# A change to a kernel

A Trainium2 kernel in raw Bass. Each change is traced through the code before it is run; then its result is given, and at the end why.

## The kernel

This version passes the check below. Parts that the changes do not touch are left out, as marked.

~~~python
import concourse.bass as bass
from concourse import mybir
from contextlib import ExitStack
def kernel_body(
    nc: bass.Bass,
    x: bass.AP,
    src: bass.AP,
    dst: bass.AP,
    edge_attr: bass.AP,
    edge_type: bass.AP,
    edge_weight: bass.AP,
    W1n: bass.AP,
    b1n: bass.AP,
    W2n: bass.AP,
    b2n: bass.AP,
    W1e: bass.AP,
    b1e: bass.AP,
    W2e: bass.AP,
    b2e: bass.AP,
    res_w: bass.AP,
    dp_scale: bass.AP,
    gamma: bass.AP,
# ... lines 23 to 27 left out
):
# ... lines 29 to 31 left out
    ALU = mybir.AluOpType
    ACT = mybir.ActivationFunctionType
    AX = mybir.AxisListType
    P = 128
    N, F = x.shape
    E, DE = edge_attr.shape
    R, B = w_comp.shape
    H = W1n.shape[1]
    SLOPE, EPS = 0.1, 1e-5
    assert F == 64 and H == P and DE * 4 == P and B == 4 and 2 * F == P
    NB = -(-N // P)
    LAST_ROWS = N - (NB - 1) * P
    PAIRS = NB // 2
    assert NB == 2 * PAIRS and PAIRS % 2 == 1
    J = 4
    ST = P * J
    FULL = E // ST
    TAIL_P = (E - FULL * ST) // J
    assert TAIL_P * J == E - FULL * ST and 0 < TAIL_P < P
    GROUP = 5
    BODY = 2 * GROUP
    BODIES = FULL // BODY
    assert FULL == BODY * BODIES
    TILES = FULL + 1
    AHEAD = 5
    assert BODY % AHEAD == 0
    CH = 7
    CHUNKS = NB // CH
    assert CH * CHUNKS == NB and CH * F <= 512
    RC = FULL // P
    R_REST = FULL - RC * P
    node_table = nc.dram_tensor("node_table", (NB * P, F), f32, kind="Internal").ap()
    rel_table = nc.dram_tensor("rel_table", (NB * P * R, F), f32, kind="Internal").ap()
    def grouped(a):
        return a[0 : FULL * ST].rearrange("(g s p j) -> g p s j", s=GROUP, p=P, j=J)
    def rest(a):
        return a[FULL * ST : E].rearrange("(p j) -> p j", j=J)
# ... lines 69 to 72 left out
    with ctx:
        def sb(name, shape, dt=f32):
            return ctx.enter_context(nc.sbuf_tensor(name, shape, dt))
        def pb(name, shape, dt=f32):
            return ctx.enter_context(nc.psum_tensor(name, shape, dt))
        def sem(name):
            return ctx.enter_context(nc.semaphore(name))
        x_sb = sb("x_sb", [P, NB, F])
        acc = sb("acc", [P, 2, (NB + 1) * P])
# ... lines 82 to 93 left out
        )
        assert at_w + 2 * CH * F <= NB * F - P
        DST, SRC, TYPE, WEIGHT = range(4)
        RCH = RC + 2
        raw_lists = acc[:, 1, 0 : 4 * RCH * ST].rearrange("p (n c e) -> p n c e", n=4, c=RCH)
        int_lists = acc[:, 1, 0 : 3 * RCH * ST].bitcast(i32).rearrange("p (n c e) -> p n c e", n=3, c=RCH)
        src_turned = acc[:, 1, 4 * RCH * ST : 4 * RCH * ST + TILES * J].bitcast(i32).rearrange("p (t j) -> p t j", j=J)
        rel_rows = acc[:, 1, 0 : CH * R * F].rearrange("p (b q) -> p b q", b=CH)
        fresh = acc[:, 1, CH * R * F : CH * (R + 1) * F].rearrange("p (b f) -> p b f", b=CH)
        rows = sb("rows", [P, BODY, J, F])
        attr = sb("attr", [P, 2, GROUP, J * DE])
        src_ix = sb("src_ix", [P, BODY, J], i32)
        rel = sb("rel", [P, TILES + 1, J])
        row_ix = sb("row_ix", [P, TILES, J], i32)
        enorm = sb("enorm", [P, TILES, J])
        x_pair = rows[:, 0, :, :].rearrange("p (k b) f -> p k (b f)", k=2)
        attrT = sb("attrT", [P, P])
        node_xT = [attrT[:], rows[:, 1, 0:2, :].rearrange("p j f -> p (j f)")]
        low = sb("low", [P, 2, 2 * P])
        hid = sb("hid", [P, 2, 2 * P])
        ident = sb("ident", [P, P])
        iota_i = work_i[:, NB * F - P : NB * F]
# ... lines 116 to 141 left out
        rel_w = sb("rel_w", [F, R, F])
        xT = sb("xT", [F, 2, P])
# ... lines 144 to 161 left out
        ps_o = [pb(f"ps_o{k}", [P, 512]) for k in range(2)]
        ps_agg0 = pb("ps_agg0", [P, 512])
        ps_agg1 = pb("ps_agg1", [P, 512])
        ps_x = pb("ps_x", [P, 512])
        ps_fin = pb("ps_fin", [P, 512])
        iota_ps = ps_x[:, 2 * P : 3 * P]
        ps_xT = ps_T[:, P : 2 * P]
        sums = [[ps_agg0, ps_agg1], [ps_agg0, ps_agg1, ps_o[0], ps_o[1], ps_z]]
        ps_span = [ps_agg0, ps_agg1]
        centred = ps_fin[:, 0 : CH * F].rearrange("p (b f) -> p b f", f=F)
        inv_std = ps_fin[:, CH * F : CH * F + CH]
        node_z = [ps_z, ps_x]
        node_psT = [ps_T, ps_agg0]
        list_banks = [ps_o[0], ps_o[1], ps_z, ps_fin]
        s_node_const = sem("s_node_const")
        s_edge_const = sem("s_edge_const")
        s_x_first = sem("s_x_first")
        s_x = sem("s_x")
        s_x_rest = sem("s_x_rest")
        s_lists = sem("s_lists")
        s_pads = sem("s_pads")
        lists_cast = sem("lists_cast")
        list_turned = sem("list_turned")
# ... lines 185 to 191 left out
        rel_made = sem("rel_made")
        rel_staged = sem("rel_staged")
# ... lines 194 to 231 left out
        added = [sem(f"added{l}") for l in range(2)]
# ... lines 233 to 241 left out
        block_copied = [sem(f"block_copied{l}") for l in range(2)]
        block_turned = [sem(f"block_turned{l}") for l in range(2)]
        chunk_zeroed = sem("chunk_zeroed")
        block = ctx.enter_context(nc.Block())
        def tile_of(i, u):
            return i * BODY + u
        def slot_of(u):
            return u % BODY
        def half_of(u):
            return (u % BODY) // GROUP
        def uses(i, u):
            return i + (u // BODY) + 1
        def next_chunk(engine, done, limit, k, work_on):
            engine.reg_load(limit, final[0:1, bass.ds(k, 1)])
            with engine.If(engine.snap(done) < engine.snap(limit)):
                work_on(engine.snap(done, min_val=0, max_val=CHUNKS - 2))
                engine.reg_add(done, done, 1)
        def remaining_chunks(engine, done, limit, work_on):
            engine.reg_load(limit, final[0:1, BODIES : BODIES + 1])
            with engine.While(lambda: engine.snap(done) < engine.snap(limit)):
                work_on(engine.snap(done, min_val=0, max_val=CHUNKS - 2))
                engine.reg_add(done, done, 1)
            work_on(CHUNKS - 1)
        def along_partitions(a):
            return a.rearrange("(p o) -> p o", o=1)
        def to_all(a, n):
            return a.rearrange("(o f) -> o f", o=1).to_broadcast([P, n])
        NODE_CONSTS = (
# ... lines 270 to 278 left out
        EDGE_CONSTS = tuple(
# ... lines 280 to 285 left out
            (b1e_c[F:P, :], along_partitions(b1e)),
            (gamma_r[:], to_all(gamma, F)),
            (beta_r[:], to_all(beta, F)),
            (hbias_r[:], to_all(h_bias, F)),
            (basis[:], rel_basis.rearrange("b i o -> i b o")),
            (wcomp_r[:].rearrange("p r b -> p (r b)"), to_all(w_comp.rearrange("r b -> (r b)"), R * B)),
        )
        ZERO_CUT = (NB + 1) * P // 2
        NORM_AFTER = 2
        FIRST = 4
        CUT = 28
        NODE_STORES = PAIRS // 2 + 1
        ALL_GATHERS = 16 * J
        LAST_TAKEN = ((127, 126, 125, TAIL_P), (120, 100, 96, TAIL_P))
        @block.sync
        def _(sp):
            x_main = x[0 : (NB - 1) * P, :].rearrange("(b p) f -> p b f", p=P)
            sp.dma_start(x_sb[:, 0:FIRST, :], x_main[:, 0:FIRST, :]).then_inc(s_x_first, 16)
            sp.dma_start(x_sb[:, FIRST:CUT, :], x_main[:, FIRST:CUT, :]).then_inc(s_x, 16)
            sp.wait_ge(s_zero, 4)
            sp.dma_start(x_sb[:, CUT : NB - 1, :], x_main[:, CUT:, :]).then_inc(s_x_rest, 16)
            sp.dma_start(x_sb[0:LAST_ROWS, NB - 1, :], x[(NB - 1) * P : N, :]).then_inc(s_x_rest, 16)
            def load_list(n, a):
                o = raw_lists if n == WEIGHT else int_lists
                sp.dma_start(
                    o[:, n, 0:RC, :], a[0 : RC * P * ST].rearrange("(c p e) -> p c e", c=RC, p=P)
                ).then_inc(s_lists, 16)
                sp.dma_start(
                    o[0:R_REST, n, RC, :], a[RC * P * ST : FULL * ST].rearrange("(p e) -> p e", e=ST)
                ).then_inc(s_lists, 16)
                sp.dma_start(
                    o[0:1, n, RC + 1, 0 : TAIL_P * J], a[FULL * ST : E].rearrange("(o e) -> o e", o=1)
                ).then_inc(s_lists, 16)
            def load_attr(h, g):
                sp.dma_start(attr[:, h, :, :], attr_groups[g]).then_inc(attr_loaded[h], 16)
            def load_attr_tail():
                sp.dma_start(attr[0:TAIL_P, 0, 0, :], attr_rest).then_inc(attr_loaded[0], 16)
            done, limit = (sp.alloc_register(f"sp_{n}") for n in ("done", "limit"))
            rel_chunks = rel_table.rearrange("(c b p r) f -> c p b (r f)", c=CHUNKS, p=P, r=R)
            out_chunks = out[0 : (CHUNKS - 1) * CH * P, :].rearrange("(c b p) f -> c p b f", b=CH, p=P)
            def store_rel(c):
                parts = [(b, b + 1) for b in range(CH)] if isinstance(c, int) else [(0, CH)]
                for lo, hi in parts:
                    sp.wait_ge(rel_staged, c * CH + hi)
                    sp.sem_inc(loads_begun, 1)
                    sp.dma_start(rel_chunks[c][:, lo:hi, :], rel_rows[:, lo:hi, :]).then_inc(table2_ready, 16)
            def store_out(c):
                sp.wait_ge(normed[1], c + 1)
                if isinstance(c, int):
                    lo, hi = c * CH, NB - 1
                    sp.dma_start(
                        out[lo * P : hi * P, :].rearrange("(b p) f -> p b f", p=P), x_sb[:, lo:hi, :]
                    ).then_inc(s_out, 16)
                    sp.dma_start(out[hi * P : N, :], x_sb[0:LAST_ROWS, hi, :]).then_inc(s_out, 16)
                    return
                sp.dma_start(out_chunks[c], x_sb[:, bass.ds(c * CH, CH), :]).then_inc(s_out, 16)
            def layer0_loads():
                sp.reg_mov(done, 0)
                with sp.Fori(0, BODIES - 1) as i:
                    for h in range(2):
                        sp.wait_ge(transposed, i * BODY + (h + 1) * GROUP)
                        load_attr(h, i * 2 + (2 + h))
                    next_chunk(sp, done, limit, i, store_rel)
                sp.wait_ge(transposed, (BODIES - 1) * BODY + GROUP)
                load_attr_tail()
            def layer1_stores():
                sp.reg_mov(done, 0)
                with sp.Fori(0, BODIES - 1) as i:
                    sp.wait_ge(added[1], i * BODY + (BODY + 1))
                    next_chunk(sp, done, limit, i + 1, store_out)
            for o, a in EDGE_CONSTS:
# ... lines 357 to 365 left out
            with sp.Fori(0, PAIRS // 2) as i:
                sp.wait_ge(node_out, i * 2 + 2)
                sp.dma_start(table_v[i], xt_all[:, bass.ds(i * 4, 4), :]).then_inc(table_ready, 16)
            sp.wait_ge(node_out, PAIRS)
            sp.dma_start(
# ... lines 371 to 378 left out
            sp.wait_ge(s_out, 16 * (CHUNKS + 1))
        @block.gpsimd
        def _(pool):
            nc.gpsimd.memset(W1n_d[:], 0.0).then_inc(s_zero, 1)
            nc.gpsimd.memset(W1e_d[:], 0.0).then_inc(s_zero, 1)
            nc.gpsimd.memset(W2e_d[:], 0.0).then_inc(s_zero, 1)
            nc.gpsimd.memset(x_sb[:, NB - 1, :], 0.0).then_inc(s_zero, 1)
            nc.gpsimd.memset(ident[:], 0.0).then_inc(s_pool, 1)
            nc.gpsimd.iota(iota_i, pattern=[[1, P]], base=0, channel_multiplier=0).then_inc(s_pool, 1)
            nc.gpsimd.memset(zero_c[:], 0.0).then_inc(s_pool, 1)
            pool.wait_ge(s_pool, 3)
            nc.gpsimd.affine_select(
                out=ident[:], in_=ident[:], compare_op=ALU.not_equal, fill=1.0, base=0,
                pattern=[[-1, P]], channel_multiplier=1,
            ).then_inc(s_pool, 1)
            nc.gpsimd.memset(ones_3[:], 1.0).then_inc(s_pool, 1)
            nc.gpsimd.memset(rel[:, FULL:, :], -1.0).then_inc(s_pads, 1)
            nc.gpsimd.memset(enorm[:, FULL:, :], 0.0).then_inc(s_pads, 1)
            nc.gpsimd.memset(src_turned[:, FULL:, :], 0).then_inc(s_pads, 1)
            nc.gpsimd.memset(row_ix[:, FULL:, :], 0).then_inc(s_pads, 1)
            def stage(q, k):
                nc.gpsimd.tensor_copy(
                    x_pair[:, k, :], x_sb[:, bass.ds(q * 2, 2), :].rearrange("p b f -> p (b f)")
                ).then_inc(node_staged, 1)
            def stage_pairs(first, end):
                with pool.Fori(first // 2, end // 2) as i:
                    for k in range(2):
                        pool.wait_ge(node_T, i * 2 + (k - 1))
                        stage(i * 2 + k, k)
# ... lines 408 to 415 left out
            stage(PAIRS - 1, 0)
            nc.gpsimd.memset(acc[0:F, 0, 0:ZERO_CUT], 0.0).then_inc(s_pool, 1)
            def gather(l, t):
                table = (node_table, rel_table)[l]
                if l == 1:
                    lists = row_ix
                else:
                    lists = src_ix if t < BODY else src_turned
                if l == 0 and t == 0:
                    pool.wait_ge(src_first, 16 * 2)
                if l == 0 and t == BODY:
                    pool.wait_ge(list_taken, 5)
                if t >= BODY:
                    pool.wait_ge((msg_ready, tile_done)[l], t + 1 - BODY)
                taken = (P,) * J if t < FULL else LAST_TAKEN[l]
                for j in range(J):
                    nc.gpsimd.indirect_dma_start(
                        rows[0 : taken[j], slot_of(t), j, :], None, table,
                        bass.IndirectOffsetOnAxis(ap=lists[0 : taken[j], t, j : j + 1], axis=0),
                    ).then_inc(gathered[l][slot_of(t)], 16)
            for l in range(2):
                ready, count = ((table_ready, 16 * NODE_STORES), (table2_ready, 16 * (CHUNKS - 1 + CH)))[l]
                pool.wait_ge(ready, count)
                if l == 1:
                    pool.wait_ge(row_taken, 4)
                for t in range(TILES):
                    gather(l, t)
        @block.scalar
        def _(act):
            act.wait_ge(s_zero, 4)
# ... lines 446 to 450 left out
            def node_copy(q, k):
                act.wait_ge(node_T, q + 1)
                nc.scalar.copy(node_xT[k], node_psT[k][:, 0:P]).then_inc(node_copied, 1)
            def node_lower(q, k):
                act.wait_ge(node_mm1, q + 1)
                nc.scalar.activation(
                    low[:, k, :], node_z[k][:, 0 : 2 * P], ACT.Identity, bias=b1n_low[:], scale=SLOPE
                ).then_inc(node_low, 1)
# ... lines 459 to 471 left out
            def edge_copy(i, u):
                act.wait_ge(transposed, tile_of(i, u) + 1)
                nc.scalar.copy(attrT[:], ps_T[:, 0:P]).then_inc(attr_copied, 1)
            def edge_lower(i, u):
                act.wait_ge(mm1_done, tile_of(i, u) + 1)
                nc.scalar.activation(
                    low[:, 0, :], ps_z[:, 0 : 2 * P], ACT.Identity, bias=b1e_low[:], scale=SLOPE
                ).then_inc(low_ready, 1)
            def step(i, u, last=TILES):
                if last is None or i * BODY + u + 2 < TILES:
                    edge_lower(i, u + 2)
                if last is None or i * BODY + u + 3 < TILES:
                    edge_copy(i, u + 3)
            copied, rooted, limit = (act.alloc_register(f"act_{n}") for n in ("copied", "rooted", "limit"))
            tabled = act.alloc_register("act_tabled")
            def root(count):
                act.wait_ge(var_ready, count)
                nc.scalar.activation(var, var, ACT.Sqrt).then_inc(std_ready, 1)
            def copy_blocks(l, c, tiles):
                if isinstance(c, int):
                    return
                act.wait_ge(added[l], tiles + 1)
                for b in range(CH):
                    act.wait_ge(block_turned[l], c * CH + (b + 1))
                    nodes = bass.ds(c * (CH * P) + b * P, P)
                    nc.scalar.copy(
                        hid[0:F, 1, (b % 2) * P : (b % 2 + 1) * P], acc[0:F, 0, nodes]
                    ).then_inc(block_copied[l], 1)
            def copy0(c, tiles):
                copy_blocks(0, c, tiles)
                if isinstance(c, int):
                    act.wait_ge(block_turned[0], c * CH + (CH + 2))
                else:
                    act.wait_ge(block_copied[0], c * CH + CH)
                nc.scalar.activation(root_ahead[:], zero_c[:], ACT.Sqrt).then_inc(root_tables, 1)
                n = (CH + isinstance(c, int)) * P
                nc.scalar.copy(
                    acc[0:F, 0, bass.ds(c * (CH * P), n)], zero_c[0:F, :].to_broadcast([F, n])
                ).then_inc(chunk_zeroed, 1)
            def roots0(c):
                for norm in range(2):
                    root(c * 2 + (norm + 1))
            def finish1(c, tiles):
                copy_blocks(1, c, tiles)
                root(c + (2 * CHUNKS + 1))
            def rel_copies(c):
                act.wait_ge(normed[0], c + 1)
                nc.scalar.copy(x_sb[:, bass.ds(c * CH, CH), :], fresh).then_inc(x_kept, 1)
                act.wait_ge(table2_ready, c * 16)
                act.sem_inc(copies_begun, 1)
                def turned(b):
                    act.wait_ge(x_turned, c * CH + (b + 1))
                    nc.scalar.copy(xT[:, b % 2, :], ps_xT[0:F, :]).then_inc(xT_ready, 1)
                turned(0)
                for b in range(CH):
                    if b + 1 < CH:
                        turned(b + 1)
                    act.wait_ge(rel_made, c * CH + (b + 1))
                    nc.scalar.copy(rel_rows[:, b, :], ps_fin[:, :]).then_inc(rel_staged, 1)
            def finish0(c):
                copy0(c, TILES)
                roots0(c)
                rel_copies(c)
            act.wait_ge(s_pads, 4)
            for n, o in ((SRC, src_turned), (WEIGHT, enorm)):
                for c, bank in enumerate(list_banks):
                    act.wait_ge(list_turned, n * 4 + c + 1)
                    t = min(P, FULL - c * P)
                    turned = bank[:, :].rearrange("p (j t) -> p t j", j=J)
                    nc.scalar.copy(o[:, c * P : c * P + t, :], turned[:, 0:t, :]).then_inc(list_taken, 1)
                nc.scalar.copy(o[0:TAIL_P, FULL, :], turned[0:TAIL_P, t, :]).then_inc(list_taken, 1)
            act.reg_mov(tabled, 0)
            act.reg_mov(copied, 0)
            act.reg_mov(rooted, 0)
            act.wait_ge(s_control, 1)
            edge_copy(0, 0)
            edge_lower(0, 0)
            edge_copy(0, 1)
            edge_lower(0, 1)
            edge_copy(0, 2)
            with act.Fori(0, BODIES - 1) as i:
                for u in range(BODY):
                    step(i, u, None)
                    if u == NORM_AFTER:
                        next_chunk(act, rooted, limit, i, roots0)
                next_chunk(act, tabled, limit, i, rel_copies)
                next_chunk(act, copied, limit, i + 1, lambda c: copy0(c, i * BODY + BODY))
            for u in range(BODY + 1):
                step(BODIES - 1, u)
                if u == NORM_AFTER:
                    next_chunk(act, rooted, limit, BODIES - 1, roots0)
            next_chunk(act, tabled, limit, BODIES - 1, rel_copies)
            remaining_chunks(act, copied, limit, finish0)
            act.reg_mov(copied, 0)
            with act.Fori(0, BODIES - 1) as i:
                next_chunk(act, copied, limit, i + 1, lambda c: finish1(c, i * BODY + BODY))
            remaining_chunks(act, copied, limit, lambda c: finish1(c, TILES))
        @block.vector
        def _(dve):
            steps = [0]
            def link(ins):
                steps[0] += 1
                ins.then_inc(s_dve, 1)
                dve.wait_ge(s_dve, steps[0])
# ... lines 576 to 579 left out
            def node_hidden(q, k):
                dve.wait_ge(node_low, q + 1)
                nc.vector.scalar_tensor_tensor(
                    hid[:, k, :], node_z[k][:, 0 : 2 * P], b1n_c[:], low[:, k, :], ALU.add, ALU.max
                ).then_inc(node_hid, 1)
            def node_store(q, k):
                dve.wait_ge(node_mm2, q + 1)
                nc.vector.tensor_tensor(
                    xt_all[:, bass.ds(q * 2, 2), :],
                    ps_o[k][:, 0 : 2 * F].rearrange("p (b f) -> p b f", b=2),
                    b2n_r[:].rearrange("p (o f) -> p o f", o=1).to_broadcast([P, 2, F]),
                    ALU.add,
                ).then_inc(node_out, 1)
# ... lines 593 to 625 left out
            nc.vector.tensor_copy(
                raw_lists[0:1, whole, RC + 1, 0 : TAIL_P * J], int_lists[0:1, whole, RC + 1, 0 : TAIL_P * J]
            ).then_inc(lists_cast, 1)
            dve.wait_ge(table_ready, 16 * NODE_STORES)
            dve.wait_ge(s_bcast, 1)
            nc.vector.tensor_copy(iota_ps, iota_f[:])
            nc.vector.tensor_scalar(shifts[:], iota_f[:, 0 : NB + 1], float(P), None, ALU.mult)
            nc.vector.tensor_copy(control[:, :, 0], ps_span[1][0:1, 0:TILES])
            nc.vector.tensor_copy(control[:, :, 1], ps_span[0][0:1, 0:TILES])
            link(nc.vector.tensor_copy(base[:], ps_span[0][:, 0:TILES]))
            def relative(o, turned, t, n):
                rows_p = o.shape[0]
                return nc.vector.tensor_tensor(
                    o, turned,
                    base[0:rows_p, t : t + n].rearrange("p (t o) -> p t o", o=1).to_broadcast([rows_p, n, J]),
                    ALU.subtract,
                )
            dve.wait_ge(s_pads, 4)
            for c, bank in enumerate(list_banks):
                dve.wait_ge(list_turned, c + 1)
                n = min(P, FULL - c * P)
                turned = bank[:, :].rearrange("p (j t) -> p t j", j=J)
                link(relative(rel[:, c * P : c * P + n, :], turned[:, 0:n, :], c * P, n))
                if n == P:
                    dve.sem_inc(rel_taken, 1)
            link(relative(rel[0:TAIL_P, FULL : FULL + 1, :], turned[0:TAIL_P, n : n + 1, :], FULL, 1))
            dve.sem_inc(rel_taken, 1)
            def row_of(o, sources, types):
                return nc.vector.scalar_tensor_tensor(o, sources, float(R), types, ALU.mult, ALU.add)
            for c, bank in enumerate(list_banks):
                dve.wait_ge(list_turned, TYPE * 4 + c + 1)
                n = min(P, FULL - c * P)
                dve.wait_ge(list_taken, c + 1 if n == P else 5)
                tiles = slice(c * P, c * P + n)
                turned = bank[:, :].rearrange("p (j t) -> p t j", j=J)
                link(row_of(row_ix[:, tiles, :], src_turned[:, tiles, :], turned[:, 0:n, :]))
                if n == P:
                    dve.sem_inc(row_taken, 1)
# ... lines 664 to 700 left out
            def span_of(i, u):
                dve.reg_load(
                    [further[u % 2], window[u % 2]],
                    control[0:1, bass.ds(tile_of(i, u), 1), :].rearrange("p o v -> p (o v)"),
                )
            def rel_of(s):
                return rel[:, bass.ds(s, 1), :].rearrange("p o j -> p (o j)")
            def one_hot(o, r):
                return nc.vector.tensor_tensor(
                    o,
                    iota_ps.rearrange("p (o n) -> p o n", o=1).to_broadcast([P, J, P]),
                    r.rearrange("p (j o) -> p j o", o=1).to_broadcast([P, J, P]),
                    ALU.is_equal,
                )
            def add_window(first, bank):
                a = acc[0:F, 0, bass.ds(first, P)]
                return nc.vector.tensor_tensor(a, a, bank[0:F, 0:P], ALU.add)
            def window_of(ring):
                return dve.snap(window[ring], min_val=0, max_val=NB * P)
            def add_sums(l, i, u, bank, last=False):
                if last or l == 1:
                    dve.wait_ge(added[l], tile_of(i, u) + 1)
                dve.wait_ge(scattered[l], tile_of(i, u) + 1)
                add_window(window_of(u % 2), bank).then_inc(added[l], 1)
            def extras(l, i, u):
                s, ring = tile_of(i, u), u % 2
                with dve.While(lambda: dve.snap(further[ring]) > 0):
                    dve.wait_ge(added[l], s + 2)
                    dve.reg_add(x_done, x_done, 1)
                    moved = rel[:, TILES, :]
# ... lines 731 to 745 left out
            def weighted_hot(o, r, s):
                weights = enorm[:, bass.ds(s, 1), :].rearrange("p o j -> p (o j)")
                for j in range(J):
                    last = nc.vector.tensor_scalar(
                        o[:, j, :], iota_ps, r[:, j : j + 1], weights[:, j : j + 1], ALU.is_equal, ALU.mult)
                return last
            def main_one_hot(i, u):
                if u > 0 or not (isinstance(i, int) and i == 0):
                    dve.wait_ge(added[0], tile_of(i, u))
                one_hot(onehot[:, u % 2, :, :], rel_of(tile_of(i, u)))
            def edge_hidden(i, u):
                dve.wait_ge(low_ready, tile_of(i, u) + 1)
                nc.vector.scalar_tensor_tensor(
                    hid[:, 0, :], ps_z[:, 0 : 2 * P], b1e_c[:], low[:, 0, :], ALU.add, ALU.max
                ).then_inc(hid_ready, 1)
            def message(i, u):
                dve.wait_ge(gathered[0][slot_of(u)], uses(i, u) * ALL_GATHERS)
                dve.wait_ge(mm2_done, tile_of(i, u) + 1)
                nc.vector.tensor_tensor(
                    msg[:, u % 2, :, :].rearrange("p j f -> p (j f)"),
                    ps_o[u % 2][:, 0 : J * F],
                    rows[:, slot_of(u), :, :].rearrange("p j f -> p (j f)"),
                    ALU.mult,
                ).then_inc(msg_ready, 1)
            def prepare0(i, u):
                span_of(i, u)
                main_one_hot(i, u)
                message(i, u)
            def step0(i, u, last=None):
                if last is None or u + 1 <= last:
                    prepare0(i, u + 1)
                if last is None or u + 2 <= last:
                    edge_hidden(i, u + 2)
                add_sums(0, i, u, sums[0][u % 2], last is not None and u == last)
                extras(0, i, u)
# ... lines 781 to 786 left out
            STEPS0, STEPS1 = 18, 9
            def over_features(ap):
                return ap.rearrange("p (b o) -> p b o", o=1).to_broadcast([P, CH, F])
            def over_blocks(ap):
                return ap.rearrange("p (o f) -> p o f", o=1).to_broadcast([P, CH, F])
            def in_chunk(c, l):
                taken = [0]
                def link_c(ins):
                    taken[0] += 1
                    ins.then_inc(chunk_steps, 1)
                    first = c * STEPS0 if l == 0 else c * STEPS1 + CHUNKS * STEPS0
                    dve.wait_ge(chunk_steps, first + taken[0])
                return link_c, taken
            def layer_norm(link_c, count, target, kept=None):
                link_c(nc.vector.tensor_reduce(mean, centred, axis=AX.X, op=ALU.add))
                link_c(nc.vector.tensor_scalar(mean, mean, 1.0 / F, None, ALU.mult))
                link_c(nc.vector.tensor_tensor(deviation, centred, over_features(mean), ALU.subtract))
                link_c(nc.vector.tensor_tensor(squares, deviation, deviation, ALU.mult))
                link_c(nc.vector.tensor_reduce(var, squares, axis=AX.X, op=ALU.add))
                nc.vector.tensor_scalar(var, var, 1.0 / F, EPS, ALU.mult, ALU.add).then_inc(var_ready, 1)
                dve.wait_ge(std_ready, count)
                link_c(nc.vector.reciprocal(inv_std, var))
                if kept is not None:
                    dve.wait_ge(x_turned, kept * CH)
                    dve.sem_inc(norms_begun, 1)
                    dve.wait_ge(x_kept, kept)
                    dve.sem_inc(norms_begun, 1)
                return nc.vector.tensor_tensor(target, deviation, over_features(inv_std), ALU.mult)
            def finish0(c):
                link_c, taken = in_chunk(c, 0)
                x_c = x_sb[:, bass.ds(c * CH, CH), :]
                dve.wait_ge(block_turned[0], c * CH + (CH + 2))
                link_c(nc.vector.scalar_tensor_tensor(
                    centred, ps_fin[:, 0 : CH * F].rearrange("p (b f) -> p b f", f=F), scale_c[:], x_c,
                    ALU.mult, ALU.add))
                link_c(layer_norm(link_c, c * 2 + 1, centred))
                link_c(nc.vector.tensor_tensor(centred, centred, over_blocks(gamma_r[:]), ALU.mult))
                link_c(nc.vector.tensor_tensor(centred, centred, over_blocks(beta_r[:]), ALU.add))
                link_c(nc.vector.tensor_tensor(centred, centred, x_c, ALU.add))
                link_c(layer_norm(link_c, c * 2 + 2, fresh, c))
                assert taken[0] == STEPS0, taken
                dve.sem_inc(fin_read[0], 1)
                dve.sem_inc(normed[0], 1)
            def finish1(c):
                link_c, taken = in_chunk(c, 1)
                dve.wait_ge(x_kept, CHUNKS)
                dve.wait_ge(block_turned[1], c * CH + (CH + 2))
                link_c(nc.vector.tensor_tensor(
                    centred, ps_fin[:, 0 : CH * F].rearrange("p (b f) -> p b f", f=F), over_blocks(hbias_r[:]), ALU.add))
                x_c = x_sb[:, bass.ds(c * CH, CH), :]
                link_c(nc.vector.scalar_tensor_tensor(centred, centred, 0.0, x_c, ALU.max, ALU.add))
                link_c(layer_norm(link_c, c + (2 * CHUNKS + 1), x_c))
                dve.sem_inc(fin_read[1], 1)
                dve.sem_inc(normed[1], 1)
                assert taken[0] == STEPS1, taken
            dve.reg_mov(done, 0)
            dve.reg_mov(x_done, 0)
# ... lines 844 to 846 left out
            with dve.Fori(0, BODIES - 1) as i:
                for u in range(BODY):
                    step0(i, u)
                    if u == NORM_AFTER:
                        next_chunk(dve, done, limit, i, finish0)
            for u in range(BODY + 1):
                step0(BODIES - 1, u, last=BODY)
# ... lines 854 to 856 left out
            def prepare1(i, u):
                s = tile_of(i, u)
                weighted_hot(onehot[:, u % AHEAD, :, :], rel_of(s), s).then_inc(hot_ready, 1)
            def add_supertile1(i, u, last=False):
                span_of(i, u)
                add_sums(1, i, u, sums[1][u % AHEAD], last)
                extras(1, i, u)
                dve.sem_inc(tile_done, 1)
# ... lines 865 to 884 left out
        def _(pe):
            pe.wait_ge(s_pool, 5)
            def node_transpose(q, k):
                pe.wait_ge(node_staged, q + 1)
                nc.tensor.transpose(node_psT[k][:, 0:P], x_pair[:, k, :], ident[:]).then_inc(node_T, 1)
            def node_first(q, k):
                pe.wait_ge(node_copied, q + 1)
                for b in range(2):
                    last = nc.tensor.matmul(
                        node_z[k][:, b * P : (b + 1) * P], W1n_d[:, b, :], node_xT[k], start=True, stop=True
                    )
                last.then_inc(node_mm1, 1)
            def node_second(q, k):
                pe.wait_ge(node_hid, q + 1)
                for b in range(2):
                    last = nc.tensor.matmul(
                        ps_o[k][:, b * F : (b + 1) * F], hid[:, k, b * P : (b + 1) * P], W2n_s[:],
                        start=True, stop=True,
                    )
                last.then_inc(node_mm2, 1)
# ... lines 905 to 930 left out
            def turn(n, c):
                bank, rows_c = list_banks[min(c, RC)], (P, R_REST, 1)[max(0, c - RC + 1)]
                m, at = (TAIL_P, R_REST) if c == RCH - 1 else (P, 0)
                by_column = raw_lists[0:rows_c, n, c, :].rearrange("p (e j) -> p e j", j=J)
                for j in range(J):
                    last = nc.tensor.matmul(
                        bank[0:m, j * P + at : j * P + at + rows_c], by_column[:, 0:m, j],
                        ident[0:rows_c, 0:rows_c], start=True, stop=True,
                    )
                return last
            def bank_free(n, c):
                if n == SRC:
                    pe.wait_ge(rel_taken, c + 1)
                elif n == TYPE:
                    pe.wait_ge(list_taken, c + 1 if c < RC else 5)
                elif n == WEIGHT:
                    pe.wait_ge(row_taken, c + 1)
# ... lines 948 to 957 left out
            def attr_transpose(i, u):
                if u % GROUP == 0:
                    pe.wait_ge(attr_loaded[half_of(u)], uses(i, u) * 16)
                nc.tensor.transpose(ps_T[:, 0:P], attr[:, half_of(u), u % GROUP, :], ident[:]).then_inc(
                    transposed, 1
                )
            def edge_first(i, u):
                pe.wait_ge(attr_copied, tile_of(i, u) + 1)
                for pr in range(2):
                    last = nc.tensor.matmul(
                        ps_z[:, pr * P : (pr + 1) * P], W1e_d[:, pr, :], attrT[:], start=True, stop=True
                    )
                last.then_inc(mm1_done, 1)
            def edge_second(i, u):
                pe.wait_ge(hid_ready, tile_of(i, u) + 1)
                nc.tensor.matmul(
                    ps_o[u % 2][:, 0 : J * F], ones_3[:], b2e_3[:], start=True, stop=False, skip_group_check=True
                )
                for pr in range(2):
                    last = nc.tensor.matmul(
                        ps_o[u % 2][:, pr * P : (pr + 1) * P], hid[:, 0, pr * P : (pr + 1) * P], W2e_d[:],
                        start=False, stop=(pr == 1), skip_group_check=True,
                    )
                last.then_inc(mm2_done, 1)
            def sum_by_target(data, hot, bank):
                for j in range(J):
                    last = nc.tensor.matmul(
                        bank[0:F, 0:P], data[:, j, :], hot[:, j, :], start=(j == 0), stop=(j == J - 1)
                    )
                return last
            def scatter(l, i, u):
# ... lines 989 to 993 left out
                else:
                    pe.wait_ge(gathered[1][slot_of(u)], uses(i, u) * ALL_GATHERS)
                    pe.wait_ge(hot_ready, s + 1)
                    data, hot, bank = rows[:, slot_of(u), :, :], onehot[:, u % AHEAD, :, :], sums[1][u % AHEAD]
                sum_by_target(data, hot, bank).then_inc(scattered[l], 1)
                with pe.While(lambda: pe.snap(further) > 0):
                    pe.reg_sub(further, further, 1)
                    pe.reg_add(x_done, x_done, 1)
                    pe.wait_ge(x_onehot_ready[l], pe.snap(x_done))
                    sum_by_target(data, onehot_x, ps_x).then_inc(x_scattered[l], 1)
            def step0(i, u, last=None):
                scatter(0, i, u)
                if last is None or u + 2 <= last:
                    edge_second(i, u + 2)
                if last is None or u + 3 <= last:
                    edge_first(i, u + 3)
                if last is None or u + 4 <= last:
                    attr_transpose(i, u + 4)
            done, limit, tabled = (pe.alloc_register(f"pe_{n}") for n in ("done", "limit", "tabled"))
            def finish(l, c):
                pe.wait_ge(fin_read[l], c + 1)
                if isinstance(c, int):
                    pe.wait_ge(added[l], TILES + 1)
                for b in range(CH):
                    if isinstance(c, int):
                        block = acc[0:F, 0, (c * CH + b) * P : (c * CH + b + 1) * P]
                    else:
                        pe.wait_ge(block_copied[l], c * CH + (b + 1))
                        block = hid[0:F, 1, (b % 2) * P : (b % 2 + 1) * P]
                    nc.tensor.matmul(
                        ps_fin[:, b * F : (b + 1) * F], block, ident[0:F, 0:F], start=True, stop=True,
                    ).then_inc(block_turned[l], 1)
            def finish0(c):
                finish(0, c)
            def finish1(c):
                finish(1, c)
            def rel_products(c):
                pe.wait_ge(normed[0], c + 1)
                pe.sem_inc(products_begun, 1)
                def turned(b):
                    nc.tensor.matmul(
                        ps_xT[0:F, :], fresh[:, b, :], ident[:], start=True, stop=True,
                    ).then_inc(x_turned, 1)
                turned(0)
                for b in range(CH):
                    pe.wait_ge(xT_ready, c * CH + (b + 1))
                    if b + 1 < CH:
                        turned(b + 1)
                    pe.wait_ge(rel_staged, c * CH + b)
                    nc.tensor.matmul(
                        ps_fin[:, :], xT[:, b % 2, :], rel_w[:].rearrange("p r f -> p (r f)"), start=True, stop=True,
                    ).then_inc(rel_made, 1)
                pe.wait_ge(rel_staged, c * CH + CH)
            def finish_whole0(c):
                finish0(c)
                rel_products(c)
            for l in range(2):
                pe.sem_inc(block_turned[l], 2)
            pe.reg_mov(done, 0)
            pe.reg_mov(tabled, 0)
            pe.reg_mov(x_done, 0)
            pe.wait_ge(s_control, 1)
            pe.wait_ge(rel_w_ready, 1)
            pe.wait_ge(s_b2e3, 16)
            pe.wait_ge(s_edge_const, 16 * len(EDGE_CONSTS))
            pe.wait_ge(list_taken, 10)
            attr_transpose(0, 0)
            edge_first(0, 0)
            attr_transpose(0, 1)
            for u in range(2):
                edge_second(0, u)
                edge_first(0, u + 1)
                attr_transpose(0, u + 2)
            with pe.Fori(0, BODIES - 1) as i:
                for u in range(BODY):
                    step0(i, u)
                next_chunk(pe, tabled, limit, i, rel_products)
                next_chunk(pe, done, limit, i + 1, finish0)
            for u in range(BODY + 1):
                step0(BODIES - 1, u, last=BODY)
            next_chunk(pe, tabled, limit, BODIES - 1, rel_products)
            remaining_chunks(pe, done, limit, finish_whole0)
            pe.reg_mov(done, 0)
            pe.reg_mov(x_done, 0)
            with pe.Fori(0, BODIES - 1) as i:
                for u in range(BODY):
                    scatter(1, i, u)
                next_chunk(pe, done, limit, i + 1, finish1)
            for u in range(BODY + 1):
                scatter(1, BODIES - 1, u)
            remaining_chunks(pe, done, limit, finish1)
_INS = ['x', 'src', 'dst', 'edge_attr_32', 'edge_type_8', 'edge_weight1', 'L0_gnn_W1n', 'L0_gnn_b1n', 'L0_gnn_W2n',
        'L0_gnn_b2n', 'L0_gnn_W1e', 'L0_gnn_b1e', 'L0_gnn_W2e', 'L0_gnn_b2e', 'L0_gnn_res_w', 'L0_gnn_dp_scale',
        'L0_gnn_gamma', 'L0_gnn_beta', 'L1_gnn_weight', 'L1_gnn_w_comp', 'L1_gnn_h_bias']
_OUTS = [((12500, 64), 'float32')]
def kernel(**inputs):
# ... lines 1090 to 1095 left out
    for name in _INS:
        a = _np.ascontiguousarray(inputs[name])
        arrays[f"in_{name}_dram"] = a
        args.append(nc.dram_tensor(f"in_{name}_dram", a.shape, _mybir.dt.from_np(a.dtype), kind="ExternalInput").ap())
    for i, (shape, dtype) in enumerate(_OUTS):
        dt = _mybir.dt.from_np(_np.dtype(dtype))
        args.append(nc.dram_tensor(f"out_{i}_dram", shape, dt, kind="ExternalOutput").ap())
# ... lines 1103 to 1107 left out
~~~

## The check

Each version is built for the chip and then run in the instruction-level simulator with its race detector on. The run must end, and the outputs must be finite and agree with the reference within bounds. A version can fail by a data race, a semaphore race, a deadlock, NaN or inf, wrong values, a read of memory that it has not written, or a refusal by the build. The simulator fills memory that was never written with NaN and refuses most reads of bytes that still belong to an earlier tile.

## Change 1, to the kernel above

~~~diff
--- before.py
+++ after.py
@@ -100,6 +100,7 @@
         src_turned = acc[:, 1, 4 * RCH * ST : 4 * RCH * ST + TILES * J].bitcast(i32).rearrange("p (t j) -> p t j", j=J)
         rel_rows = acc[:, 1, 0 : CH * R * F].rearrange("p (b q) -> p b q", b=CH)
         fresh = acc[:, 1, CH * R * F : CH * (R + 1) * F].rearrange("p (b f) -> p b f", b=CH)
+        to_turn = acc[0:F, 1, CH * (R + 1) * F : CH * (R + 1) * F + CH * P]
         rows = sb("rows", [P, BODY, J, F])
         attr = sb("attr", [P, 2, GROUP, J * DE])
         src_ix = sb("src_ix", [P, BODY, J], i32)
@@ -168,6 +169,7 @@
         ps_xT = ps_T[:, P : 2 * P]
         sums = [[ps_agg0, ps_agg1], [ps_agg0, ps_agg1, ps_o[0], ps_o[1], ps_z]]
         ps_span = [ps_agg0, ps_agg1]
+        ps_rel = [ps_fin, ps_agg1]
         centred = ps_fin[:, 0 : CH * F].rearrange("p (b f) -> p b f", f=F)
         inv_std = ps_fin[:, CH * F : CH * F + CH]
         node_z = [ps_z, ps_x]
@@ -292,11 +294,11 @@
         )
         ZERO_CUT = (NB + 1) * P // 2
         NORM_AFTER = 2
+        TABLE_AFTER = 6
         FIRST = 4
         CUT = 28
         NODE_STORES = PAIRS // 2 + 1
         ALL_GATHERS = 16 * J
-        LAST_TAKEN = ((127, 126, 125, TAIL_P), (120, 100, 96, TAIL_P))
         @block.sync
         def _(sp):
             x_main = x[0 : (NB - 1) * P, :].rearrange("(b p) f -> p b f", p=P)
@@ -394,8 +396,6 @@
             nc.gpsimd.memset(ones_3[:], 1.0).then_inc(s_pool, 1)
             nc.gpsimd.memset(rel[:, FULL:, :], -1.0).then_inc(s_pads, 1)
             nc.gpsimd.memset(enorm[:, FULL:, :], 0.0).then_inc(s_pads, 1)
-            nc.gpsimd.memset(src_turned[:, FULL:, :], 0).then_inc(s_pads, 1)
-            nc.gpsimd.memset(row_ix[:, FULL:, :], 0).then_inc(s_pads, 1)
             def stage(q, k):
                 nc.gpsimd.tensor_copy(
                     x_pair[:, k, :], x_sb[:, bass.ds(q * 2, 2), :].rearrange("p b f -> p (b f)")
@@ -427,11 +427,11 @@
                     pool.wait_ge(list_taken, 5)
                 if t >= BODY:
                     pool.wait_ge((msg_ready, tile_done)[l], t + 1 - BODY)
-                taken = (P,) * J if t < FULL else LAST_TAKEN[l]
+                n = P if t < FULL else TAIL_P
                 for j in range(J):
                     nc.gpsimd.indirect_dma_start(
-                        rows[0 : taken[j], slot_of(t), j, :], None, table,
-                        bass.IndirectOffsetOnAxis(ap=lists[0 : taken[j], t, j : j + 1], axis=0),
+                        rows[0:n, slot_of(t), j, :], None, table,
+                        bass.IndirectOffsetOnAxis(ap=lists[0:n, t, j : j + 1], axis=0),
                     ).then_inc(gathered[l][slot_of(t)], 16)
             for l in range(2):
                 ready, count = ((table_ready, 16 * NODE_STORES), (table2_ready, 16 * (CHUNKS - 1 + CH)))[l]
@@ -491,18 +491,14 @@
                 if isinstance(c, int):
                     return
                 act.wait_ge(added[l], tiles + 1)
-                for b in range(CH):
-                    act.wait_ge(block_turned[l], c * CH + (b + 1))
-                    nodes = bass.ds(c * (CH * P) + b * P, P)
-                    nc.scalar.copy(
-                        hid[0:F, 1, (b % 2) * P : (b % 2 + 1) * P], acc[0:F, 0, nodes]
-                    ).then_inc(block_copied[l], 1)
+                act.wait_ge(block_turned[l], c * CH + 1)
+                nc.scalar.copy(to_turn, acc[0:F, 0, bass.ds(c * (CH * P), CH * P)]).then_inc(block_copied[l], 1)
             def copy0(c, tiles):
                 copy_blocks(0, c, tiles)
                 if isinstance(c, int):
-                    act.wait_ge(block_turned[0], c * CH + (CH + 2))
+                    act.wait_ge(block_turned[0], c * CH + (CH + 1))
                 else:
-                    act.wait_ge(block_copied[0], c * CH + CH)
+                    act.wait_ge(block_copied[0], c + 1)
                 nc.scalar.activation(root_ahead[:], zero_c[:], ACT.Sqrt).then_inc(root_tables, 1)
                 n = (CH + isinstance(c, int)) * P
                 nc.scalar.copy(
@@ -527,12 +523,12 @@
                     if b + 1 < CH:
                         turned(b + 1)
                     act.wait_ge(rel_made, c * CH + (b + 1))
-                    nc.scalar.copy(rel_rows[:, b, :], ps_fin[:, :]).then_inc(rel_staged, 1)
+                    nc.scalar.copy(rel_rows[:, b, :], ps_rel[b % 2][:, :]).then_inc(rel_staged, 1)
             def finish0(c):
                 copy0(c, TILES)
                 roots0(c)
                 rel_copies(c)
-            act.wait_ge(s_pads, 4)
+            act.wait_ge(s_pads, 2)
             for n, o in ((SRC, src_turned), (WEIGHT, enorm)):
                 for c, bank in enumerate(list_banks):
                     act.wait_ge(list_turned, n * 4 + c + 1)
@@ -554,13 +550,15 @@
                     step(i, u, None)
                     if u == NORM_AFTER:
                         next_chunk(act, rooted, limit, i, roots0)
-                next_chunk(act, tabled, limit, i, rel_copies)
+                    if u == TABLE_AFTER:
+                        next_chunk(act, tabled, limit, i, rel_copies)
                 next_chunk(act, copied, limit, i + 1, lambda c: copy0(c, i * BODY + BODY))
             for u in range(BODY + 1):
                 step(BODIES - 1, u)
                 if u == NORM_AFTER:
                     next_chunk(act, rooted, limit, BODIES - 1, roots0)
-            next_chunk(act, tabled, limit, BODIES - 1, rel_copies)
+                if u == TABLE_AFTER:
+                    next_chunk(act, tabled, limit, BODIES - 1, rel_copies)
             remaining_chunks(act, copied, limit, finish0)
             act.reg_mov(copied, 0)
             with act.Fori(0, BODIES - 1) as i:
@@ -640,7 +638,7 @@
                     base[0:rows_p, t : t + n].rearrange("p (t o) -> p t o", o=1).to_broadcast([rows_p, n, J]),
                     ALU.subtract,
                 )
-            dve.wait_ge(s_pads, 4)
+            dve.wait_ge(s_pads, 2)
             for c, bank in enumerate(list_banks):
                 dve.wait_ge(list_turned, c + 1)
                 n = min(P, FULL - c * P)
@@ -815,7 +813,7 @@
             def finish0(c):
                 link_c, taken = in_chunk(c, 0)
                 x_c = x_sb[:, bass.ds(c * CH, CH), :]
-                dve.wait_ge(block_turned[0], c * CH + (CH + 2))
+                dve.wait_ge(block_turned[0], c * CH + (CH + 1))
                 link_c(nc.vector.scalar_tensor_tensor(
                     centred, ps_fin[:, 0 : CH * F].rearrange("p (b f) -> p b f", f=F), scale_c[:], x_c,
                     ALU.mult, ALU.add))
@@ -830,7 +828,7 @@
             def finish1(c):
                 link_c, taken = in_chunk(c, 1)
                 dve.wait_ge(x_kept, CHUNKS)
-                dve.wait_ge(block_turned[1], c * CH + (CH + 2))
+                dve.wait_ge(block_turned[1], c * CH + (CH + 1))
                 link_c(nc.vector.tensor_tensor(
                     centred, ps_fin[:, 0 : CH * F].rearrange("p (b f) -> p b f", f=F), over_blocks(hbias_r[:]), ALU.add))
                 x_c = x_sb[:, bass.ds(c * CH, CH), :]
@@ -1014,12 +1012,13 @@
                 pe.wait_ge(fin_read[l], c + 1)
                 if isinstance(c, int):
                     pe.wait_ge(added[l], TILES + 1)
+                else:
+                    pe.wait_ge(block_copied[l], c + 1)
                 for b in range(CH):
                     if isinstance(c, int):
                         block = acc[0:F, 0, (c * CH + b) * P : (c * CH + b + 1) * P]
                     else:
-                        pe.wait_ge(block_copied[l], c * CH + (b + 1))
-                        block = hid[0:F, 1, (b % 2) * P : (b % 2 + 1) * P]
+                        block = to_turn[:, b * P : (b + 1) * P]
                     nc.tensor.matmul(
                         ps_fin[:, b * F : (b + 1) * F], block, ident[0:F, 0:F], start=True, stop=True,
                     ).then_inc(block_turned[l], 1)
@@ -1027,7 +1026,8 @@
                 finish(0, c)
             def finish1(c):
                 finish(1, c)
-            def rel_products(c):
+            def rel_products(c, tiles):
+                pe.wait_ge(added[0], tiles)
                 pe.wait_ge(normed[0], c + 1)
                 pe.sem_inc(products_begun, 1)
                 def turned(b):
@@ -1039,16 +1039,17 @@
                     pe.wait_ge(xT_ready, c * CH + (b + 1))
                     if b + 1 < CH:
                         turned(b + 1)
-                    pe.wait_ge(rel_staged, c * CH + b)
+                    if b >= 2:
+                        pe.wait_ge(rel_staged, c * CH + (b - 1))
                     nc.tensor.matmul(
-                        ps_fin[:, :], xT[:, b % 2, :], rel_w[:].rearrange("p r f -> p (r f)"), start=True, stop=True,
+                        ps_rel[b % 2][:, :], xT[:, b % 2, :], rel_w[:].rearrange("p r f -> p (r f)"), start=True, stop=True,
                     ).then_inc(rel_made, 1)
                 pe.wait_ge(rel_staged, c * CH + CH)
             def finish_whole0(c):
                 finish0(c)
-                rel_products(c)
+                rel_products(c, TILES + 1)
             for l in range(2):
-                pe.sem_inc(block_turned[l], 2)
+                pe.sem_inc(block_turned[l], 1)
             pe.reg_mov(done, 0)
             pe.reg_mov(tabled, 0)
             pe.reg_mov(x_done, 0)
@@ -1067,11 +1068,13 @@
             with pe.Fori(0, BODIES - 1) as i:
                 for u in range(BODY):
                     step0(i, u)
-                next_chunk(pe, tabled, limit, i, rel_products)
+                    if u == TABLE_AFTER:
+                        next_chunk(pe, tabled, limit, i, lambda c: rel_products(c, i * BODY + (TABLE_AFTER + 1)))
                 next_chunk(pe, done, limit, i + 1, finish0)
             for u in range(BODY + 1):
                 step0(BODIES - 1, u, last=BODY)
-            next_chunk(pe, tabled, limit, BODIES - 1, rel_products)
+                if u == TABLE_AFTER:
+                    next_chunk(pe, tabled, limit, BODIES - 1, lambda c: rel_products(c, tile_of(BODIES - 1, u) + 1))
             remaining_chunks(pe, done, limit, finish_whole0)
             pe.reg_mov(done, 0)
             pe.reg_mov(x_done, 0)
~~~

### Trace

1. The diff in order.
 - `to_turn`: 64 partitions of `acc[:,1]`, CH*P columns.
 - `ps_rel = [ps_fin, ps_agg1]` and `TABLE_AFTER = 6` are new; `LAST_TAKEN` goes.
 - Pool: two pad memsets go (`src_turned`, `row_ix` at FULL); the tail gathers take TAIL_P rows for every j; the `s_pads` waits drop 4 to 2 in ACT and DVE.
 - ACT `copy_blocks`: seven copies into `hid[.,1]` become one into `to_turn`; `block_copied` counts chunks, and the `block_turned` waits drop by one.
 - ACT `rel_copies` reads `ps_rel[b % 2]` and runs at u == 6; PE `rel_products` moves likewise, gains `added[0]`, and relaxes `rel_staged`.
 - PE `finish` reads `to_turn`; the initial `block_turned` increment becomes 1.

2. Does `to_turn` overlap live bytes? N = 12500 gives NB = 98, CHUNKS = 14. `ps_fin[:, :]` of 512 columns fills one `rel_rows` block of R*F, so R = 8. `rel_rows` is columns 0:3584, `fresh` 3584:4032, and `to_turn` starts at 7*9*64 = 4032 and ends at 4928. The row of `acc` has 99*128 = 12672 columns. E is not printed, so the list region is symbolic: `src_turned` starts at 4*RCH*ST, and RCH is at least 3 whenever RC is at least 1, giving 6144 or more. That clears 4928. `to_turn` does lie inside the raw lists.

3. Are the raw lists finished when ACT first writes `to_turn`? ACT earlier waits `list_turned, n*4+c+1` for SRC and for WEIGHT up to the last bank, after PE has read the lists. PE completes matmuls in program order, so the final count covers all list reads, and the DVE casts precede those reads. The first `copy0` comes long after. Other views of this buffer in the left-out allocation lines cannot be checked.

4. Handoff counts for `to_turn`. Initial `block_turned` is 1. Chunk 0: ACT waits 1, copies, `block_copied` = 1; PE waits c+1 = 1 and issues seven matmuls, giving 8. DVE waits 0+7+1 = 8: all seven. Chunk 1: ACT waits 8, so PE has read chunk 0. Chunk 12: ACT waits 85, PE waits `block_copied` 13. Chunk 13 is the int case: no copy; PE reads `acc` after `added[l], TILES + 1`, and ACT waits 13*7+8 = 99 before zeroing, which is 1+98. Exact.

5. Can ACT zero `acc` before its own copy has read it? `act.wait_ge(block_copied[0], c + 1)` stands between them. In layer 1, `block_turned[1]` starts at 1 and chunk 0 waits 1; could ACT overwrite layer 0's `to_turn`? It first waits `added[1]`, fed by layer 1 scatters that PE issues after all its layer 0 reads. Closed.

6. Is `ps_agg1` free at b = 1? In layer 0 it is `sums[0][1]`, odd tiles. At u = 6 PE has issued scatter 5 (agg1) and 6 (agg0). How is `added[0]` offset? `extras` waits `added[l], s + 2` after tile s is added, and `finish` waits TILES + 1, so there is one starting increment. Tile 5 of body i brings it to i*10+7. PE waits `i * BODY + (TABLE_AFTER + 1)`, the same i*10+7. The last body passes tile_of(BODIES-1, 6)+1, again +7. The DVE read of agg1 is therefore finished. In the tail, TILES + 1 means all adds are done. DVE may be adding tile 6 from agg0 meanwhile, another bank, or extras from `ps_x`, another too.

7. Inner loop of `rel_products`. b=0 writes `ps_fin`, after `normed[0], c + 1`, so DVE has left it. b=1 writes agg1. b=2 waits `rel_staged` c*7+1, copy 0 done. b=3 waits +2, copy 1 done. b=6 waits +5, copy 4 done, the last user of `ps_fin`. The end waits +7, so agg1 is drained before scatter 7. ACT reading one bank and PE writing the other is no collision; the Trainium skill's PSUM page makes bank and quadrant the unit.

8. `xT` slots: does `turned(b+1)` on ACT overwrite what product b-1 reads? ACT waited `rel_made` c*7+b in the preceding trip, so product b-1 completed. `ps_xT` is rewritten only after `xT_ready` c*7+b+1. Both hold with two product banks.

9. `ps_xT` shares the `ps_T` bank with the attribute transpose. At u = 6, PE `edge_first` for tile 9 waits `attr_copied` 10, ACT's last read of `ps_T`. ACT does that in step 6, before `rel_copies`; its next read, tile 10, is in step 7, after them. No concurrent access; `start=True` clears bits, not tile 10's data.

10. Does moving the work make a cycle? ACT step 6 needs `mm1_done` 9 and `transposed` 10, both from PE step 5. PE step 6 needs `hid_ready` 9 (DVE step 6, fed by ACT step 6) and `attr_copied` 10 (ACT step 6). PE's `added` wait needs DVE step 5. DVE's chunk norm is at u = 2, with ACT's roots at u = 2, so `normed` arrives. DVE step 7 may wait for `low_ready` 10 from ACT step 7, but nothing in `rel_products` waits on DVE step 7. SP reaches `store_rel` after `transposed` i*10+10, given at PE step 5, having already loaded the half that tile 10 needs. ACT's `table2_ready, c*16` concerns the preceding chunk's store. No cycle.

11. Do the counters still match? Finish call k = i+1 ends body i; norm, root and table calls use k = i+1 in body i+1 at u = 2 and 6. The limits are unchanged, so chunk c is tabled before finish c+1 writes `ps_fin`. The final body uses BODIES-1 at u = 6, then `remaining_chunks`.

12. Removed pads. Two memsets remain on `s_pads` and both waits are 2. Who reads `src_turned[TAIL_P:, FULL]`? The gather now stops at n = TAIL_P, and ACT writes `o[0:TAIL_P, FULL, :]` under `list_taken`, of which Pool waits for 5. The tail write of `row_ix` is among left-out lines; the gather takes only 0:TAIL_P of it after `row_taken, 4`.

13. Rows TAIL_P..127 of slot 0 in tile FULL now hold tile FULL-10's gather, or its leftovers. Written and finite? Yes: that tile gathered all 128. Do they add anything? `rel[:, FULL:, :]` is -1 there, so the one-hot is zero; in layer 1 `enorm` is 0 as well. Zero times finite is zero. Overwriting is ordered by `msg_ready` or `tile_done`.

14. Legality: `to_turn[:, b*P:(b+1)*P]` is a K = 64, M = 128 stationary operand at partition 0, with `ident[0:F, 0:F]` also at 0. The ACT copy is SBUF to SBUF. Each product is 512 fp32 columns, one bank. The lambdas are called at once, so the late-bound `u` is 6.

15. Weighing: no fault follows from the printed lines. The riskiest new access is the product into `ps_agg1` amid the scatters, closed by `pe.wait_ge(added[0], tiles)` before and `pe.wait_ge(rel_staged, c * CH + CH)` after. What is left open is only hidden views of `acc[:,1]` and hidden tail readers. The forecast is that the version passes.

Verdict before the run: it passes the check (chance of passing: 85 in 100).

### Result

The version passed the check. It also gave the right result on a Trainium2 chip.

## Why change 1 passed

A near version failed with a data race:

~~~text
PsumBankConflict: PSUM bank conflict (core 0): Activation READ(ps_fin) and the earlier PE WRITE(ps_fin) both use PSUM bank 7, partitions 0-31, and nothing orders them: the earlier instruction is PE instruction #1532 and engine Activation is only synchronized with PE instructions through #1531.
Prior Instruction I-15573 :  PE Matmult wait:S[rel_staged]>=R[PE_tmp_15570] out=[dt.float32@ps_fin_set+256:[[512, 128], [1, 256]]] in=[dt.float32@rel_w_set+256:[[512, 64], [1, 256]], dt.float32@xT_set:[[256, 64], [1, 128]]] start_tensor_calc=True stop_tensor_calc=True tile_size=(64, 128) tile_position=(0, 0)  update:S[rel_made]++1
[cut]
~~~

From that version to this one (the hunks that bear on the fault; 3 others are left out):

~~~diff
--- before.py
+++ after.py
@@ -171,4 +170,5 @@
         sums = [[ps_agg0, ps_agg1], [ps_agg0, ps_agg1, ps_o[0], ps_o[1], ps_z]]
         ps_span = [ps_agg0, ps_agg1]
+        ps_rel = [ps_fin, ps_agg1]
         centred = ps_fin[:, 0 : CH * F].rearrange("p (b f) -> p b f", f=F)
         inv_std = ps_fin[:, CH * F : CH * F + CH]
@@ -523,8 +523,6 @@
                     if b + 1 < CH:
                         turned(b + 1)
-                    for h in range(2):
-                        act.wait_ge(rel_made, (c * CH + b) * 2 + (h + 1))
-                        half = slice(h * HALF, (h + 1) * HALF)
-                        nc.scalar.copy(rel_rows[:, b, half], ps_fin[:, half]).then_inc(rel_staged, 1)
+                    act.wait_ge(rel_made, c * CH + (b + 1))
+                    nc.scalar.copy(rel_rows[:, b, :], ps_rel[b % 2][:, :]).then_inc(rel_staged, 1)
             def finish0(c):
                 copy0(c, TILES)
@@ -1031,5 +1027,6 @@
             def finish1(c):
                 finish(1, c)
-            def rel_products(c):
+            def rel_products(c, tiles):
+                pe.wait_ge(added[0], tiles)
                 pe.wait_ge(normed[0], c + 1)
                 pe.sem_inc(products_begun, 1)
@@ -1043,17 +1040,15 @@
                     if b + 1 < CH:
                         turned(b + 1)
-                    for h in range(2):
-                        pe.wait_ge(rel_staged, (c * CH + b) * 2 + (h + 1))
-                        half = slice(h * HALF, (h + 1) * HALF)
-                        nc.tensor.matmul(
-                            ps_fin[:, half], xT[:, b % 2, :], rel_w[:].rearrange("p r f -> p (r f)")[:, half],
-                            start=True, stop=True,
-                        ).then_inc(rel_made, 1)
+                    if b >= 2:
+                        pe.wait_ge(rel_staged, c * CH + (b - 1))
+                    nc.tensor.matmul(
+                        ps_rel[b % 2][:, :], xT[:, b % 2, :], rel_w[:].rearrange("p r f -> p (r f)"), start=True, stop=True,
+                    ).then_inc(rel_made, 1)
+                pe.wait_ge(rel_staged, c * CH + CH)
             def finish_whole0(c):
                 finish0(c)
-                rel_products(c)
+                rel_products(c, TILES + 1)
             for l in range(2):
                 pe.sem_inc(block_turned[l], 1)
-            pe.sem_inc(rel_staged, 2)
             pe.reg_mov(done, 0)
             pe.reg_mov(tabled, 0)
@@ -1075,10 +1070,10 @@
                     step0(i, u)
                     if u == TABLE_AFTER:
-                        next_chunk(pe, tabled, limit, i, rel_products)
+                        next_chunk(pe, tabled, limit, i, lambda c: rel_products(c, i * BODY + (TABLE_AFTER + 1)))
                 next_chunk(pe, done, limit, i + 1, finish0)
             for u in range(BODY + 1):
                 step0(BODIES - 1, u, last=BODY)
                 if u == TABLE_AFTER:
-                    next_chunk(pe, tabled, limit, BODIES - 1, rel_products)
+                    next_chunk(pe, tabled, limit, BODIES - 1, lambda c: rel_products(c, tile_of(BODIES - 1, u) + 1))
             remaining_chunks(pe, done, limit, finish_whole0)
             pe.reg_mov(done, 0)
~~~

The pass rests on which PSUM bank each product takes. By the Trainium skill's PSUM page, two engines must not use one bank and quadrant together, even in disjoint columns; the message enforces the same rule.

The near version split one bank: `ps_fin[:, half]`. With `rel_staged` starting at 2, product k = 2b+h of chunk 0 waited for k+1, so only k-1 copies had to be finished. Copy k-1 could still be reading the other half. The message shows this: a PE write at `ps_fin_set+256`, 256 columns, against an Activation READ(ps_fin) in bank 7, with Activation synchronized only through PE #1531 while the write is #1532.

Here `ps_rel = [ps_fin, ps_agg1]` gives successive blocks separate banks, and `pe.wait_ge(rel_staged, c * CH + (b - 1))` makes block b wait until block b-2 is copied. The easiest new break is `ps_agg1`, which odd scatters use. `pe.wait_ge(added[0], tiles)` comes first: at u = 6 it asks for i*10+7, reached when tile 5 has been added, counting the start of 1. DVE may still read tile 6, but from `ps_agg0`. Afterwards `pe.wait_ge(rel_staged, c * CH + CH)` holds scatter 7 until all copies are done.

The trace in hindsight. The forecast was right. Step 7 decided it, with step 6: it tracked both product banks through b = 0 to 6 and applied the bank and quadrant rule that the near version breaks. Step 3 on other views of `acc[:,1]` and on the DVE casts, and step 12 on the tail write of `row_ix`, rested partly on left-out lines; step 6 inferred the starting increment of `added`. The pass shows no fault in the check from those hidden views or tail readers, and the chip result was right too.

To carry over. When a PSUM handoff between PE and ACT is double-buffered, check that the two buffers are in different banks, or at least different quadrants, rather than column halves of one. When the second bank is borrowed from another loop, check a wait on its last reader before and a wait on the borrowing copies after.
